# A change to a kernel

A Trainium2 kernel in Tile for eight cores. Each change is traced through the code before it is run; then its result is given, and at the end why.

## The inputs

From the reference program:

~~~python
kernel_name = 'mk_prb_d1_jaxref_r4_178fbd'
_drawn_inputs = setup_float32
def setup_float32(seed: int=0):
    np.random.seed(seed)
    _w = jnp.asarray
    def _L0_attn_setup():
        import jax, jax.numpy as jnp
        import numpy as np
        B, T, DM = (4, 512, 256)
        H, DK, DV = (16, 64, 64)
        key = jax.random.key(0)
        ks = jax.random.split(key, 6)
        s = 0.02
        x = jax.random.normal(ks[0], (B, T, DM), dtype=jnp.float32)
        Wq = jax.random.normal(ks[1], (H, DM, DK), dtype=jnp.float32) * s
        Wk = jax.random.normal(ks[2], (H, DM, DK), dtype=jnp.float32) * s
        Wv = jax.random.normal(ks[3], (H, DM, DV), dtype=jnp.float32) * s
        Wo = jax.random.normal(ks[4], (H * DV, DM), dtype=jnp.float32) * s
        bo = jnp.zeros((DM,), dtype=jnp.float32)
        return {'x': x, 'Wq': Wq, 'Wk': Wk, 'Wv': Wv, 'Wo': Wo, 'bo': bo}
    _L0_attn_in = _L0_attn_setup()
    def _L0_ffn_setup():
        import jax, jax.numpy as jnp
        import numpy as np
        B, S, D = (2, 512, 256)
        I = 128
        E = 16
        TOP_K = 2
        def _mlp(x, wg, wu, wd):
            return jnp.einsum('bsi,id->bsd', jax.nn.silu(x @ wg) * (x @ wu), wd)
        key = jax.random.key(0)
        ks = jax.random.split(key, 10)
        sc_d = 1.0 / np.sqrt(D)
        sc_i = 1.0 / np.sqrt(I)
        return {'x': jax.random.normal(ks[0], (B, S, D), dtype=jnp.float32), 'gate_w': jax.random.normal(ks[1], (D, E), dtype=jnp.float32) * sc_d, 'gate_b': jnp.zeros((E,), dtype=jnp.float32), 'shared_wg': jax.random.normal(ks[2], (D, I), dtype=jnp.float32) * sc_d, 'shared_wu': jax.random.normal(ks[3], (D, I), dtype=jnp.float32) * sc_d, 'shared_wd': jax.random.normal(ks[4], (I, D), dtype=jnp.float32) * sc_i, 'experts_wg': jax.random.normal(ks[5], (E, D, I), dtype=jnp.float32) * sc_d, 'experts_wu': jax.random.normal(ks[6], (E, D, I), dtype=jnp.float32) * sc_d, 'experts_wd': jax.random.normal(ks[7], (E, I, D), dtype=jnp.float32) * sc_i}
    _L0_ffn_in = _L0_ffn_setup()
    _d = {'L0_attn_x': _L0_attn_in['x'], 'L0_attn_Wq': _L0_attn_in['Wq'], 'L0_attn_Wk': _L0_attn_in['Wk'], 'L0_attn_Wv': _L0_attn_in['Wv'], 'L0_attn_Wo': _L0_attn_in['Wo'], 'L0_attn_bo': _L0_attn_in['bo'], 'L0_ffn_gate_w': _L0_ffn_in['gate_w'], 'L0_ffn_gate_b': _L0_ffn_in['gate_b'], 'L0_ffn_shared_wg': _L0_ffn_in['shared_wg'], 'L0_ffn_shared_wu': _L0_ffn_in['shared_wu'], 'L0_ffn_shared_wd': _L0_ffn_in['shared_wd'], 'L0_ffn_experts_wg': _L0_ffn_in['experts_wg'], 'L0_ffn_experts_wu': _L0_ffn_in['experts_wu'], 'L0_ffn_experts_wd': _L0_ffn_in['experts_wd']}
    _x0 = _d['L0_attn_x']
    _d['L0_attn_x'] = jax.random.normal(jax.random.fold_in(jax.random.key(0), 1), (16, 512, 256), dtype=_x0.dtype)
    del _x0
    return _d
def setup_float32(seed=0):
    import zlib
    import numpy as np
    out = dict(_drawn_inputs(seed))
    spreads = {'L0_attn_bo': (0.0, 0.379), 'L0_ffn_gate_b': (0.0, 0.1)}
    factors = {'L0_attn_Wq': 8.0, 'L0_attn_Wk': 8.0, 'L0_attn_Wv': 5.061, 'L0_attn_Wo': 5.084}
    for name, (base, spread) in spreads.items():
        noise = np.random.default_rng([zlib.crc32(name.encode()), seed]).standard_normal(out[name].shape)
        drawn = base * np.exp(spread * noise) if base else spread * noise
        out[name] = jnp.asarray(drawn.astype(out[name].dtype))
    for name, factor in factors.items():
        out[name] = (out[name] * factor).astype(out[name].dtype)
    return out
def setup_inputs():
    return {k: jnp.asarray(v).astype(jnp.bfloat16) for k, v in setup_float32(0).items()}
~~~

## The kernel

This version passes the check below.

~~~python
import contextlib
from concourse import bass, mybir
from concourse.libnrt import (
    PhysicalAddress,
    get_dma_mask_from_physical,
    logical_to_physical_core_id,
)
BF = mybir.dt.bfloat16
F32 = mybir.dt.float32
U32 = mybir.dt.uint32
I32 = mybir.dt.int32
ACTF = mybir.ActivationFunctionType
ALU = mybir.AluOpType
AX = mybir.AxisListType
ET = mybir.EngineType
_SH = ("core_a", "core_b", "hbm")
def input_shard_spec():
    return {"L0_attn_x": (_SH, None, None)}
def _mask_from(src_logical, dst_logical, node):
    s = logical_to_physical_core_id(src_logical, node, trn_type="TRN2")
    d = logical_to_physical_core_id(dst_logical, node, trn_type="TRN2")
    return get_dma_mask_from_physical(s, d), d
def kernel(tc, ins, outs):
    nc = tc.nc
    x_d = ins["L0_attn_x"]
    out_d = outs[0]
    pid = nc.sync.partition_id()
    NT = 8
    D = 256
    H = 16
    DK = 64
    E = 16
    I = 128
    NM = 32
    NP = 4
    with contextlib.ExitStack() as ctx:
        ent = ctx.enter_context
        const = ent(tc.sbuf_pool(name="const", bufs=1))
        big = ent(tc.sbuf_pool(name="big", bufs=1))
        wk = ent(tc.sbuf_pool(name="wk", bufs=2))
        ptp = ent(tc.sbuf_pool(name="ptp", bufs=4))
        ps_s = ent(tc.psum_pool(name="ps_s", bufs=2))
        ps_g = ent(tc.psum_pool(name="ps_g", bufs=2))
        ps_c = ent(tc.psum_pool(name="ps_c", bufs=2))
        scr_x = tc.dram_tile([NM * 128, D], BF, name="scr_x")
        scr_y = tc.dram_tile([NM * 128, D], BF, name="scr_y")
        x_sb = big.tile([128, NT, D], BF, name="x_sb")
        for b in range(2):
            nc.sync.dma_start(
                out=x_sb[:, 4 * b : 4 * b + 4, :],
                in_=x_d[b, :, :].rearrange("(j p) d -> p j d", p=128),
            )
        wq = big.tile([128, 2, H, DK], BF, name="wq")
        wkk = big.tile([128, 2, H, DK], BF, name="wkk")
        wv = big.tile([128, H, 2, DK], BF, name="wv")
        def wload(wt, nm, h0, h1):
            src = ins["L0_attn_" + nm][h0:h1, :, :].rearrange("h (p c) k -> p h c k", p=128)
            if nm == "Wv":
                nc.sync.dma_start(out=wt[:, h0:h1], in_=src)
            else:
                for c in range(2):
                    nc.sync.dma_start(out=wt[:, c, h0:h1], in_=src[:, :, c])
        wload(wkk, "Wk", 0, 8)
        wload(wq, "Wq", 0, 8)
        gw = const.tile([128, 2, E], BF, name="gw")
        nc.sync.dma_start(out=gw[:], in_=ins["L0_ffn_gate_w"][:, :].rearrange("(p c) e -> p c e", p=128))
        gb = const.tile([128, E], BF, name="gb")
        nc.sync.dma_start(out=gb[:], in_=ins["L0_ffn_gate_b"][None, :].to_broadcast([128, E]))
        wload(wv, "Wv", 0, 8)
        wload(wv, "Wv", 8, 16)
        wload(wkk, "Wk", 8, 16)
        wload(wq, "Wq", 8, 16)
        bo = const.tile([128, D], BF, name="bo")
        nc.sync.dma_start(out=bo[:], in_=ins["L0_attn_bo"][None, :].to_broadcast([128, D]))
        zt = const.tile([128, 2048], BF, name="zt")
        nc.gpsimd.memset(zt[:], 0.0)
        for g in range(4):
            nc.sync.dma_start(out=scr_x[g * 1024 : (g + 1) * 1024, :].rearrange("(p j) d -> p (j d)", p=128), in_=zt[:])
        wg = big.tile([128, E + 1, 2, I], BF, name="wg")
        wu = big.tile([128, E + 1, 2, I], BF, name="wu")
        wd = big.tile([128, E + 1, D], BF, name="wd")
        for h in range(2):
            es = slice(8 * h, 8 * h + 8)
            nc.sync.dma_start(out=wg[:, es], in_=ins["L0_ffn_experts_wg"][es, :, :].rearrange("e (p c) i -> p e c i", p=128))
            nc.sync.dma_start(out=wu[:, es], in_=ins["L0_ffn_experts_wu"][es, :, :].rearrange("e (p c) i -> p e c i", p=128))
        nc.sync.dma_start(out=wg[:, E], in_=ins["L0_ffn_shared_wg"][:, :].rearrange("(p c) i -> p c i", p=128))
        nc.sync.dma_start(out=wu[:, E], in_=ins["L0_ffn_shared_wu"][:, :].rearrange("(p c) i -> p c i", p=128))
        nc.sync.dma_start(out=wd[:, E], in_=ins["L0_ffn_shared_wd"][:, :])
        nc.sync.dma_start(out=wd[:, 0:E], in_=ins["L0_ffn_experts_wd"][:, :, :].rearrange("e i d -> i e d"))
        wo = big.tile([128, 8, D], BF, name="wo")
        nc.sync.dma_start(out=wo[:], in_=ins["L0_attn_Wo"][:, :].rearrange("(c p) d -> p c d", p=128))
        warm = const.tile([128, 1], F32, name="warm")
        nc.vector.memset(warm[:], 1.0)
        epst = const.tile([128, 1], F32, name="epst")
        nc.vector.memset(epst[:], 1e-5)
        nc.scalar.activation(warm[:], warm[:], ACTF.Sqrt)
        ident = const.tile([128, 128], BF, name="ident")
        nc.gpsimd.memset(ident[:], 0.0)
        nc.gpsimd.affine_select(out=ident[:], in_=ident[:], compare_op=ALU.not_equal, fill=1.0, base=0, pattern=[[-1, 128]], channel_multiplier=1)
        iota16 = const.tile([128, E], F32, name="iota16")
        nc.gpsimd.iota(iota16[:], pattern=[[1, E]], base=0, channel_multiplier=0, allow_small_or_imprecise_dtypes=True)
        kthr = const.tile([128, 8], F32, name="kthr")
        nc.gpsimd.iota(kthr[:], pattern=[[128, 8]], base=0, channel_multiplier=0, allow_small_or_imprecise_dtypes=True)
        iotam = const.tile([1, NM], F32, name="iotam")
        nc.gpsimd.iota(iotam[:], pattern=[[1, NM]], base=0, channel_multiplier=0, allow_small_or_imprecise_dtypes=True)
        ones = const.tile([128, 128], BF, name="ones")
        nc.gpsimd.memset(ones[:], 1.0)
        onef = const.tile([128, E], F32, name="onef")
        nc.gpsimd.memset(onef[:], 1.0)
        ltri = const.tile([128, 128], BF, name="ltri")
        nc.gpsimd.affine_select(out=ltri[:], in_=ones[:], compare_op=ALU.is_gt, fill=0.0, base=0, pattern=[[1, 128]], channel_multiplier=-1)
        vx = big.tile([128, NT, H, DK + 1], BF, name="vx")
        nc.gpsimd.memset(vx[:, :, :, DK : DK + 1], 1.0)
        st = const.tile([128, NT, 6], F32, name="st")
        mv = const.tile([128, NT, 2], F32, name="mv")
        rstd = const.tile([128, NT], F32, name="rstd")
        xn = big.tile([128, NT, D], BF, name="xn")
        xnT = big.tile([128, 2, NT * 128], BF, name="xnT")
        for b in range(2):
            for t in range(4 * b, 4 * b + 4):
                nc.vector.bn_stats(st[:, t, :], x_sb[:, t, :])
                nc.vector.bn_aggr(mv[:, t, :], st[:, t, :])
            sl = slice(4 * b, 4 * b + 4)
            nc.scalar.activation(rstd[:, sl], mv[:, sl, 1], ACTF.Sqrt, bias=epst[:])
            nc.vector.reciprocal(rstd[:, sl], rstd[:, sl])
            for t in range(4 * b, 4 * b + 4):
                nc.vector.tensor_scalar(xn[:, t, :], x_sb[:, t, :], mv[:, t, 0:1], rstd[:, t : t + 1], ALU.subtract, ALU.mult)
            for c in range(2):
                tp = ps_g.tile([128, 512], BF, name="tp", tag="g")
                for j in range(4):
                    nc.tensor.transpose(tp[:, j * 128 : (j + 1) * 128], xn[:, 4 * b + j, c::2], ident[:])
                nc.vector.tensor_copy(xnT[:, c, b * 512 : (b + 1) * 512], tp[:])
        nc.scalar.activation(warm[:], rstd[:, 4:5], ACTF.Exp)
        lg = ps_g.tile([128, NT, E], F32, name="lg", tag="g")
        for t in range(NT):
            for c in range(2):
                nc.tensor.matmul(lg[:, t, :], xnT[:, c, t * 128 : (t + 1) * 128], gw[:, c, :], start=(c == 0), stop=(c == 1))
        sg = const.tile([128, NT, E], F32, name="sg")
        nc.vector.tensor_tensor(sg[:], lg[:], gb[:].unsqueeze(1).to_broadcast([128, NT, E]), ALU.add)
        nc.scalar.activation(sg[:], sg[:], ACTF.Exp, scale=-1.0)
        nc.vector.tensor_scalar(sg[:], sg[:], 1.0, None, ALU.add)
        nc.vector.reciprocal(sg[:], sg[:])
        mx = const.tile([128, NT, 8], F32, name="mx")
        ix = const.tile([128, NT, 8], U32, name="ix")
        for t in range(NT):
            nc.vector.max(mx[:, t, :], sg[:, t, :])
            nc.vector.max_index(ix[:, t, :], mx[:, t, :], sg[:, t, :])
        ixf = const.tile([128, 2, NT], F32, name="ixf")
        nc.vector.tensor_copy(ixf[:].rearrange("p k t -> p t k"), ix[:, :, 0:2])
        sm = const.tile([128, NT], F32, name="sm")
        nc.vector.tensor_tensor(sm[:], mx[:, :, 0], mx[:, :, 1], ALU.add)
        nc.vector.reciprocal(sm[:], sm[:])
        wtop = const.tile([128, NT, 2], F32, name="wtop")
        nc.vector.tensor_tensor(wtop[:], mx[:, :, 0:2], sm[:].unsqueeze(2).to_broadcast([128, NT, 2]), ALU.mult)
        oh = const.tile([128, 2, NT, E], F32, name="oh")
        nc.vector.tensor_tensor(
            oh[:].rearrange("p k t e -> p (k t) e"),
            iota16[:].unsqueeze(1).to_broadcast([128, 2 * NT, E]),
            ixf[:].rearrange("p k t -> p (k t)").unsqueeze(2).to_broadcast([128, 2 * NT, E]),
            ALU.is_equal,
        )
        mm = const.tile([128, NT, E], BF, name="mm")
        nc.vector.tensor_tensor(mm[:], oh[:, 0], oh[:, 1], ALU.add)
        rk = ps_c.tile([128, NT + 1, E], F32, name="rk", tag="c")
        for t in range(NT):
            for u in range(t):
                nc.tensor.matmul(rk[:, t, :], ones[:], mm[:, u, :], start=(u == 0), stop=False)
            nc.tensor.matmul(rk[:, t, :], ltri[:], mm[:, t, :], start=(t == 0), stop=True)
        for u in range(NT):
            nc.tensor.matmul(rk[:, NT, :], ones[:], mm[:, u, :], start=(u == 0), stop=(u == NT - 1))
        ce = const.tile([128, E, 8], F32, name="ce")
        nc.vector.tensor_tensor(ce[:], rk[:, NT, :].unsqueeze(2).to_broadcast([128, E, 8]), kthr[:].unsqueeze(1).to_broadcast([128, E, 8]), ALU.is_gt)
        cnt = const.tile([128, E], F32, name="cnt")
        nc.vector.tensor_reduce(cnt[:], ce[:], axis=AX.X, op=ALU.add)
        endc = const.tile([128, E], F32, name="endc")
        nc.vector.tensor_tensor_scan(endc[:], onef[:], cnt[:], 0.0, ALU.mult, ALU.add)
        nc.vector.tensor_tensor(cnt[:], endc[:], cnt[:], ALU.subtract)
        posb = const.tile([128, NT, E], F32, name="posb")
        nc.vector.scalar_tensor_tensor(posb[:], cnt[:].unsqueeze(1).to_broadcast([128, NT, E]), 128.0, rk[:, 0:NT, :], ALU.mult, ALU.add)
        nc.vector.tensor_tensor(oh[:], oh[:], posb[:].unsqueeze(1).to_broadcast([128, 2, NT, E]), ALU.mult)
        slf = const.tile([128, 2, NT], F32, name="slf")
        nc.vector.tensor_reduce(slf[:], oh[:], axis=AX.X, op=ALU.add)
        slot = const.tile([128, 2, NT], U32, name="slot")
        nc.vector.tensor_copy(slot[:], slf[:])
        te = const.tile([1, NM, E], F32, name="te")
        nc.vector.tensor_tensor(te[:], endc[0:1, :].unsqueeze(1).to_broadcast([1, NM, E]), iotam[:].unsqueeze(2).to_broadcast([1, NM, E]), ALU.is_le)
        tef = const.tile([1, NM], F32, name="tef")
        nc.vector.tensor_reduce(tef[:], te[:], axis=AX.X, op=ALU.add)
        tei = const.tile([1, NM], I32, name="tei")
        nc.vector.tensor_scalar(tei[:], tef[:], float(E - 1), None, ALU.min)
        prev = []
        for t in range(NT):
            for k in range(2):
                i = nc.gpsimd.indirect_dma_start(
                    out=scr_x[:, :],
                    out_offset=bass.IndirectOffsetOnAxis(ap=slot[:, k, t : t + 1], axis=0),
                    in_=xn[:, t, :],
                    in_offset=None,
                )
                for q in prev:
                    tc.declare_no_dep(i.ins, q.ins, reason="rows of two scatters are distinct slots")
                prev.append(i)
        res = big.tile([128, NT, D], F32, name="res")
        for t in range(NT):
            nc.gpsimd.tensor_tensor(res[:, t, :], x_sb[:, t, :], xn[:, t, :], ALU.add)
            nc.gpsimd.tensor_tensor(res[:, t, :], res[:, t, :], bo[:], ALU.add)
        ctxT = big.tile([128, 8, NT * 128], BF, name="ctxT")
        osb = big.tile([128, NT, D], BF, name="osb")
        gath = big.tile([128, 8, NT, D], BF, name="gath")
        def vproj(b):
            for j in range(4):
                t = 4 * b + j
                for hf in range(2):
                    vp = ps_g.tile([128, 512], F32, name="vp", tag="g")
                    for c in range(2):
                        nc.tensor.matmul(vp[:], xnT[:, c, t * 128 : (t + 1) * 128], wv[:, hf * 8 : hf * 8 + 8, c, :], start=(c == 0), stop=(c == 1))
                    nc.scalar.copy(vx[:, t, hf * 8 : hf * 8 + 8, 0:DK], vp[:].rearrange("p (h k) -> p h k", k=DK))
        def qkproj(b, qd):
            bs = slice(b * 512, (b + 1) * 512)
            kT = wk.tile([128, 2, 512], BF, name="kT")
            qT = wk.tile([128, 2, 512], BF, name="qT")
            for k in range(2):
                p = 2 * qd + k
                for dst, w in ((kT, wkk), (qT, wq)):
                    pp = ps_g.tile([128, 512], F32, name="pp", tag="g")
                    for c in range(2):
                        nc.tensor.matmul(pp[:], w[:, c, 2 * p : 2 * p + 2, :], xnT[:, c, bs], start=(c == 0), stop=(c == 1))
                    if dst is kT:
                        nc.scalar.copy(dst[:, k, :], pp[:])
                    else:
                        nc.vector.tensor_copy(dst[:, k, :], pp[:])
            return kT, qT
        def scores(kT, qT, k, i, out_ap_of, q0):
            for hh in range(2):
                pr = slice(64 * hh, 64 * hh + 64)
                nc.tensor.matmul(out_ap_of(hh), kT[pr, k, i * 128 : (i + 1) * 128], qT[pr, k, q0:512])
        def mask(pt, o):
            nc.gpsimd.affine_select(out=pt[:, :, o : o + 128], in_=pt[:, :, o : o + 128], compare_op=ALU.is_ge, fill=0.0, base=0, pattern=[[0, 2], [1, 128]], channel_multiplier=-1)
        def sc_exp(kT, qT):
            pts = {}
            for k in range(2):
                sA = ps_s.tile([128, 2, 512], F32, name="sA", tag="s")
                scores(kT, qT, k, 0, lambda hh: sA[:, hh, :], 0)
                pA = ptp.tile([128, 2, 512], BF, name="pA")
                nc.scalar.activation(pA[:], sA[:], ACTF.Exp, scale=0.125)
                mask(pA, 0)
                sB = ps_s.tile([128, 2, 512], F32, name="sB", tag="s")
                scores(kT, qT, k, 1, lambda hh: sB[:, hh, 0:384], 128)
                scores(kT, qT, k, 3, lambda hh: sB[:, hh, 384:512], 384)
                pB = ptp.tile([128, 2, 512], BF, name="pB")
                nc.scalar.activation(pB[:], sB[:], ACTF.Exp, scale=0.125)
                for o in (0, 384):
                    mask(pB, o)
                pts[k, 0] = (pA, 0)
                pts[k, 1] = (pB, -128)
                pts[k, 3] = (pB, 0)
            sC = ps_s.tile([128, 2, 512], F32, name="sC", tag="s")
            for k in range(2):
                scores(kT, qT, k, 2, lambda hh: sC[:, hh, k * 256 : k * 256 + 256], 256)
            pC = ptp.tile([128, 2, 512], BF, name="pC")
            nc.scalar.activation(pC[:], sC[:], ACTF.Exp, scale=0.125)
            for o in (0, 256):
                mask(pC, o)
            pts[0, 2] = (pC, -256)
            pts[1, 2] = (pC, 0)
            return pts
        def pv(b, qd, pts):
            p0 = 2 * qd
            cs = wk.tile([128, 4, 4, DK], BF, name="cs")
            rc = wk.tile([128, 4, 4], F32, name="rc")
            for j in range(4):
                cp = ps_c.tile([128, 4, DK + 1], F32, name="cp", tag="c")
                for k in range(2):
                    for hh in range(2):
                        for i in range(j + 1):
                            pt, off = pts[k, i]
                            nc.tensor.matmul(
                                cp[:, 2 * k + hh, :],
                                pt[:, hh, off + j * 128 : off + (j + 1) * 128],
                                vx[:, 4 * b + i, 2 * (p0 + k) + hh, :],
                                start=(i == 0),
                                stop=(i == j),
                            )
                nc.vector.reciprocal(rc[:, j, :], cp[:, :, DK])
                nc.vector.tensor_tensor(cs[:, j], cp[:, :, 0:DK], rc[:, j, :].unsqueeze(2).to_broadcast([128, 4, DK]), ALU.mult)
            ct = ps_c.tile([128, 2, 4, 128], BF, name="ct", tag="c")
            for k in range(2):
                for j in range(4):
                    nc.tensor.transpose(ct[:, k, j, :], cs[:, j, 2 * k : 2 * k + 2, :], ident[:])
            nc.vector.tensor_copy(ctxT[:, p0 : p0 + 2, b * 512 : (b + 1) * 512], ct[:].rearrange("p k j q -> p k (j q)"))
        hTs = big.tile([128, NT * 128], BF, name="hTs")
        def glu(gp, up, dst):
            th = wk.tile([128, 512], F32, name="th")
            nc.scalar.activation(th[:], gp[:], ACTF.Tanh, scale=0.5)
            hg = wk.tile([128, 512], F32, name="hg")
            nc.vector.scalar_tensor_tensor(hg[:], th[:], 1.0, gp[:], ALU.add, ALU.mult)
            nc.vector.scalar_tensor_tensor(dst, hg[:], 0.5, up[:], ALU.mult, ALU.mult)
        def shared(b):
            bs = slice(b * 512, (b + 1) * 512)
            gp = ps_g.tile([128, 512], F32, name="gp", tag="g")
            for c in range(2):
                nc.tensor.matmul(gp[:], wg[:, E, c, :], xnT[:, c, bs], start=(c == 0), stop=(c == 1))
            up = ps_g.tile([128, 512], F32, name="up", tag="g")
            for c in range(2):
                nc.tensor.matmul(up[:], wu[:, E, c, :], xnT[:, c, bs], start=(c == 0), stop=(c == 1))
            glu(gp, up, hTs[:, bs])
        def moe_group(g):
            xe = wk.tile([128, 4, D], BF, name="xe", bufs=3)
            nc.sync.dma_start(out=xe[:], in_=scr_x[g * 512 : (g + 1) * 512, :].rearrange("(j p) d -> p j d", p=128))
            tp = ps_c.tile([128, 2, 512], BF, name="xt", tag="c")
            for c in range(2):
                for j in range(4):
                    nc.tensor.transpose(tp[:, c, j * 128 : (j + 1) * 128], xe[:, j, c::2], ident[:])
            xeT = wk.tile([128, 2, 512], BF, name="xeT")
            nc.vector.tensor_copy(xeT[:], tp[:])
            _, ev = nc.values_load_multi_w_load_instructions(
                tei[0:1, 4 * g : 4 * g + 4], engines=[ET.PE], min_val=0, max_val=E - 1,
                skip_runtime_bounds_check_because="a count of at most 16 clamped to 15 when written",
            )
            gp = ps_g.tile([128, 512], F32, name="gp", tag="g")
            up = ps_g.tile([128, 512], F32, name="up", tag="g")
            for w, ps in ((wg, gp), (wu, up)):
                for j in range(4):
                    js = slice(j * 128, (j + 1) * 128)
                    for c in range(2):
                        nc.tensor.matmul(ps[:, js], w[:, bass.ds(ev[j], 1), c, :], xeT[:, c, js], start=(c == 0), stop=(c == 1))
            hT = wk.tile([128, 512], BF, name="hT")
            glu(gp, up, hT[:])
            ysb = wk.tile([128, 4, D], BF, name="ysb")
            for m in range(2):
                yp = ps_c.tile([128, 2, D], F32, name="yp", tag="c")
                for u in range(2):
                    j = 2 * m + u
                    nc.tensor.matmul(yp[:, u, :], hT[:, j * 128 : (j + 1) * 128], wd[:, bass.ds(ev[j], 1), :])
                if m:
                    nc.vector.tensor_copy(ysb[:, 2 * m : 2 * m + 2, :], yp[:])
                else:
                    nc.scalar.copy(ysb[:, 2 * m : 2 * m + 2, :], yp[:])
            nc.sync.dma_start(out=scr_y[g * 512 : (g + 1) * 512, :].rearrange("(j p) d -> p j d", p=128), in_=ysb[:])
        def combine(b):
            for t in range(4 * b, 4 * b + 4):
                for k in range(2):
                    yg = wk.tile([128, D], BF, name="yg", bufs=8)
                    nc.gpsimd.indirect_dma_start(
                        out=yg[:],
                        out_offset=None,
                        in_=scr_y[:, :],
                        in_offset=bass.IndirectOffsetOnAxis(ap=slot[:, k, t : t + 1], axis=0),
                    )
                    nc.vector.scalar_tensor_tensor(res[:, t, :], yg[:], wtop[:, t, k : k + 1], res[:, t, :], ALU.mult, ALU.add)
        def outp(b):
            for j in range(4):
                t = 4 * b + j
                ts = slice(t * 128, (t + 1) * 128)
                op = ps_c.tile([128, D], F32, name="op", tag="c")
                nc.tensor.matmul(op[:], hTs[:, ts], wd[:, E, :], start=True, stop=False)
                for p in range(8):
                    nc.tensor.matmul(op[:], ctxT[:, p, ts], wo[:, p, :], start=False, stop=(p == 7))
                nc.vector.tensor_tensor(osb[:, t, :], op[:], res[:, t, :], ALU.add)
        def own_store(t0, n):
            b = t0 // 4
            j0 = t0 % 4
            dst = out_d[b, j0 * 128 : (j0 + n) * 128, :].rearrange("(j p) d -> p j d", p=128)
            nc.sync.dma_start(out=dst, in_=osb[:, t0 : t0 + n, :], cond=pid == 0, cond_hint=False)
        def send(cc, k):
            n = NT // NP
            sl = slice(k * n, (k + 1) * n)
            for arm in tc.SwitchCoreId([ET.Pool], n=256):
                rank = arm.logical % 8
                base = arm.logical - rank
                if rank:
                    mask, dphys = _mask_from(arm.logical, base, arm.node_id_4)
                    pa = PhysicalAddress.from_phys(dphys, node_id=arm.node_id_4)
                    cc.remote_dma(
                        gath[:, rank, sl, :],
                        osb[:, sl, :],
                        remote_sem=cc.sems[k],
                        pid=pa.pnc,
                        routing_id=pa.rid,
                        dma_engine_mask=mask,
                    )
                else:
                    if k == 0:
                        cc.wait_entry_barrier(synchronizes=[gath[:]])
                    tot = 0
                    for r in range(1, 8):
                        tot += bin(_mask_from(base + r, base, arm.node_id_4)[0]).count("1")
                    cc.wait_inc(cc.sems[k], tot, acquire=[gath[:, :, sl, :]])
        def gstore(k):
            n = NT // NP
            t0 = k * n
            b = t0 // 4
            j0 = t0 % 4
            for r in range(1, 8):
                dst = out_d[2 * r + b, j0 * 128 : (j0 + n) * 128, :].rearrange("(j p) d -> p j d", p=128)
                nc.sync.dma_start(out=dst, in_=gath[:, r, t0 : t0 + n, :], cond=pid == 0, cond_hint=False)
        with tc.collective(replica_groups=[list(range(8))], shared_outs=[gath[:]], sems=NP) as cc:
            units = [(b, qd) for b in range(2) for qd in range(4)]
            live = {}
            def front(n):
                b, qd = units[n]
                kT, qT = qkproj(b, qd)
                live[n] = sc_exp(kT, qT)
            def finish(b):
                outp(b)
                for k in (2 * b, 2 * b + 1):
                    own_store(2 * k, 2)
                    send(cc, k)
                    gstore(k)
            front(0)
            vproj(0)
            gi = 0
            for n in range(8):
                if n + 1 < 8:
                    front(n + 1)
                    if n + 1 == 4:
                        vproj(1)
                pv(units[n][0], units[n][1], live.pop(n))
                if n == 2:
                    shared(0)
                    shared(1)
                if n >= 3 and gi < 8:
                    for _ in range(3):
                        if gi < 8:
                            moe_group(gi)
                            gi += 1
                if n == 5:
                    combine(0)
                    combine(1)
                    finish(0)
            finish(1)
~~~

## The check

Each version is built for the chip and then run in the instruction-level simulator with its race detector on. The run must end, and the outputs must be finite and agree with the reference within bounds. A version can fail by a data race, a semaphore race, a deadlock, NaN or inf, wrong values, a read of memory that it has not written, or a refusal by the build. The simulator fills memory that was never written with NaN and refuses most reads of bytes that still belong to an earlier tile. Tile gives a tile its slot at its first write; tiles of one tag take their slots in the order in which the code first writes them, while other ready work may be reordered; a deadlock over slots is found when the kernel is built. The race detector takes semaphore waits and drains, with what follows from them, as order. Queue order serves between TensorE's matmuls and transposes, except in the row-tile case below; on another engine it does not order a compute instruction's write after an earlier compute instruction's read, whatever the distance. It also counts as data races, when nothing orders them, two engines on one PSUM bank and 32-partition quadrant, reads included; two matmuls from different row tiles of one tiling mode into one bank and quadrant; and two Pool instructions in which different Q7 cores both read or both write the same 16 partitions, the cores being counted from each operand's start partition. A wait on an engine's compute instruction covers its earlier compute instructions. Most reads of SBUF or PSUM bytes last written under another tensor's name are refused, padding included.

## Change 1, to the kernel above

~~~diff
--- before.py
+++ after.py
@@ -40,15 +40,14 @@
         wk = ent(tc.sbuf_pool(name="wk", bufs=2))
         ptp = ent(tc.sbuf_pool(name="ptp", bufs=4))
         ps_s = ent(tc.psum_pool(name="ps_s", bufs=2))
-        ps_g = ent(tc.psum_pool(name="ps_g", bufs=2))
-        ps_c = ent(tc.psum_pool(name="ps_c", bufs=2))
+        ps_g = ent(tc.psum_pool(name="ps_g", bufs=4))
         scr_x = tc.dram_tile([NM * 128, D], BF, name="scr_x")
         scr_y = tc.dram_tile([NM * 128, D], BF, name="scr_y")
         x_sb = big.tile([128, NT, D], BF, name="x_sb")
-        for b in range(2):
+        for b, j0, n in ((0, 0, 2), (0, 2, 2), (1, 0, 4)):
             nc.sync.dma_start(
-                out=x_sb[:, 4 * b : 4 * b + 4, :],
-                in_=x_d[b, :, :].rearrange("(j p) d -> p j d", p=128),
+                out=x_sb[:, 4 * b + j0 : 4 * b + j0 + n, :],
+                in_=x_d[b, j0 * 128 : (j0 + n) * 128, :].rearrange("(j p) d -> p j d", p=128),
             )
         wq = big.tile([128, 2, H, DK], BF, name="wq")
         wkk = big.tile([128, 2, H, DK], BF, name="wkk")
@@ -73,7 +72,7 @@
         bo = const.tile([128, D], BF, name="bo")
         nc.sync.dma_start(out=bo[:], in_=ins["L0_attn_bo"][None, :].to_broadcast([128, D]))
         zt = const.tile([128, 2048], BF, name="zt")
-        nc.gpsimd.memset(zt[:], 0.0)
+        nc.vector.memset(zt[:], 0.0)
         for g in range(4):
             nc.sync.dma_start(out=scr_x[g * 1024 : (g + 1) * 1024, :].rearrange("(p j) d -> p (j d)", p=128), in_=zt[:])
         wg = big.tile([128, E + 1, 2, I], BF, name="wg")
@@ -111,6 +110,9 @@
         nc.gpsimd.affine_select(out=ltri[:], in_=ones[:], compare_op=ALU.is_gt, fill=0.0, base=0, pattern=[[1, 128]], channel_multiplier=-1)
         vx = big.tile([128, NT, H, DK + 1], BF, name="vx")
         nc.gpsimd.memset(vx[:, :, :, DK : DK + 1], 1.0)
+        for _ in range(40):
+            wp = ps_g.tile([128, 128], F32, name="wp", tag="g")
+            nc.tensor.matmul(wp[:], ident[:], ident[:])
         st = const.tile([128, NT, 6], F32, name="st")
         mv = const.tile([128, NT, 2], F32, name="mv")
         rstd = const.tile([128, NT], F32, name="rstd")
@@ -161,7 +163,7 @@
         )
         mm = const.tile([128, NT, E], BF, name="mm")
         nc.vector.tensor_tensor(mm[:], oh[:, 0], oh[:, 1], ALU.add)
-        rk = ps_c.tile([128, NT + 1, E], F32, name="rk", tag="c")
+        rk = ps_g.tile([128, NT + 1, E], F32, name="rk", tag="g")
         for t in range(NT):
             for u in range(t):
                 nc.tensor.matmul(rk[:, t, :], ones[:], mm[:, u, :], start=(u == 0), stop=False)
@@ -189,7 +191,7 @@
         tei = const.tile([1, NM], I32, name="tei")
         nc.vector.tensor_scalar(tei[:], tef[:], float(E - 1), None, ALU.min)
         prev = []
-        for t in range(NT):
+        def scatter(t):
             for k in range(2):
                 i = nc.gpsimd.indirect_dma_start(
                     out=scr_x[:, :],
@@ -200,10 +202,6 @@
                 for q in prev:
                     tc.declare_no_dep(i.ins, q.ins, reason="rows of two scatters are distinct slots")
                 prev.append(i)
-        res = big.tile([128, NT, D], F32, name="res")
-        for t in range(NT):
-            nc.gpsimd.tensor_tensor(res[:, t, :], x_sb[:, t, :], xn[:, t, :], ALU.add)
-            nc.gpsimd.tensor_tensor(res[:, t, :], res[:, t, :], bo[:], ALU.add)
         ctxT = big.tile([128, 8, NT * 128], BF, name="ctxT")
         osb = big.tile([128, NT, D], BF, name="osb")
         gath = big.tile([128, 8, NT, D], BF, name="gath")
@@ -225,7 +223,7 @@
                     pp = ps_g.tile([128, 512], F32, name="pp", tag="g")
                     for c in range(2):
                         nc.tensor.matmul(pp[:], w[:, c, 2 * p : 2 * p + 2, :], xnT[:, c, bs], start=(c == 0), stop=(c == 1))
-                    if dst is kT:
+                    if dst is kT and (b or qd == 0):
                         nc.scalar.copy(dst[:, k, :], pp[:])
                     else:
                         nc.vector.tensor_copy(dst[:, k, :], pp[:])
@@ -269,7 +267,7 @@
             cs = wk.tile([128, 4, 4, DK], BF, name="cs")
             rc = wk.tile([128, 4, 4], F32, name="rc")
             for j in range(4):
-                cp = ps_c.tile([128, 4, DK + 1], F32, name="cp", tag="c")
+                cp = ps_g.tile([128, 4, DK + 1], F32, name="cp", tag="g")
                 for k in range(2):
                     for hh in range(2):
                         for i in range(j + 1):
@@ -283,7 +281,7 @@
                             )
                 nc.vector.reciprocal(rc[:, j, :], cp[:, :, DK])
                 nc.vector.tensor_tensor(cs[:, j], cp[:, :, 0:DK], rc[:, j, :].unsqueeze(2).to_broadcast([128, 4, DK]), ALU.mult)
-            ct = ps_c.tile([128, 2, 4, 128], BF, name="ct", tag="c")
+            ct = ps_g.tile([128, 2, 4, 128], BF, name="ct", tag="g")
             for k in range(2):
                 for j in range(4):
                     nc.tensor.transpose(ct[:, k, j, :], cs[:, j, 2 * k : 2 * k + 2, :], ident[:])
@@ -307,7 +305,7 @@
         def moe_group(g):
             xe = wk.tile([128, 4, D], BF, name="xe", bufs=3)
             nc.sync.dma_start(out=xe[:], in_=scr_x[g * 512 : (g + 1) * 512, :].rearrange("(j p) d -> p j d", p=128))
-            tp = ps_c.tile([128, 2, 512], BF, name="xt", tag="c")
+            tp = ps_g.tile([128, 2, 512], BF, name="xt", tag="g")
             for c in range(2):
                 for j in range(4):
                     nc.tensor.transpose(tp[:, c, j * 128 : (j + 1) * 128], xe[:, j, c::2], ident[:])
@@ -328,35 +326,36 @@
             glu(gp, up, hT[:])
             ysb = wk.tile([128, 4, D], BF, name="ysb")
             for m in range(2):
-                yp = ps_c.tile([128, 2, D], F32, name="yp", tag="c")
+                yp = ps_g.tile([128, 2, D], F32, name="yp", tag="g")
                 for u in range(2):
                     j = 2 * m + u
                     nc.tensor.matmul(yp[:, u, :], hT[:, j * 128 : (j + 1) * 128], wd[:, bass.ds(ev[j], 1), :])
-                if m:
-                    nc.vector.tensor_copy(ysb[:, 2 * m : 2 * m + 2, :], yp[:])
-                else:
-                    nc.scalar.copy(ysb[:, 2 * m : 2 * m + 2, :], yp[:])
+                nc.scalar.copy(ysb[:, 2 * m : 2 * m + 2, :], yp[:])
             nc.sync.dma_start(out=scr_y[g * 512 : (g + 1) * 512, :].rearrange("(j p) d -> p j d", p=128), in_=ysb[:])
-        def combine(b):
-            for t in range(4 * b, 4 * b + 4):
-                for k in range(2):
-                    yg = wk.tile([128, D], BF, name="yg", bufs=8)
-                    nc.gpsimd.indirect_dma_start(
-                        out=yg[:],
-                        out_offset=None,
-                        in_=scr_y[:, :],
-                        in_offset=bass.IndirectOffsetOnAxis(ap=slot[:, k, t : t + 1], axis=0),
-                    )
-                    nc.vector.scalar_tensor_tensor(res[:, t, :], yg[:], wtop[:, t, k : k + 1], res[:, t, :], ALU.mult, ALU.add)
+        acc = big.tile([128, NT, D], F32, name="acc")
+        def combine(t):
+            yg = wk.tile([128, 2, D], BF, name="yg", bufs=4)
+            for k in range(2):
+                nc.gpsimd.indirect_dma_start(
+                    out=yg[:, k, :],
+                    out_offset=None,
+                    in_=scr_y[:, :],
+                    in_offset=bass.IndirectOffsetOnAxis(ap=slot[:, k, t : t + 1], axis=0),
+                )
+            nc.vector.tensor_scalar(acc[:, t, :], yg[:, 0, :], wtop[:, t, 0:1], None, ALU.mult)
+            nc.vector.scalar_tensor_tensor(acc[:, t, :], yg[:, 1, :], wtop[:, t, 1:2], acc[:, t, :], ALU.mult, ALU.add)
         def outp(b):
             for j in range(4):
                 t = 4 * b + j
                 ts = slice(t * 128, (t + 1) * 128)
-                op = ps_c.tile([128, D], F32, name="op", tag="c")
-                nc.tensor.matmul(op[:], hTs[:, ts], wd[:, E, :], start=True, stop=False)
+                op = ps_g.tile([128, D], F32, name="op", tag="g")
+                nc.tensor.matmul(op[:], ident[:], x_sb[:, t, :], start=True, stop=False)
+                nc.tensor.matmul(op[:], ident[:], xn[:, t, :], start=False, stop=False)
+                nc.tensor.matmul(op[:], ones[0:1, :], bo[0:1, :], start=False, stop=False)
+                nc.tensor.matmul(op[:], hTs[:, ts], wd[:, E, :], start=False, stop=False)
                 for p in range(8):
                     nc.tensor.matmul(op[:], ctxT[:, p, ts], wo[:, p, :], start=False, stop=(p == 7))
-                nc.vector.tensor_tensor(osb[:, t, :], op[:], res[:, t, :], ALU.add)
+                nc.vector.tensor_tensor(osb[:, t, :], op[:], acc[:, t, :], ALU.add)
         def own_store(t0, n):
             b = t0 // 4
             j0 = t0 % 4
@@ -409,8 +408,11 @@
                     gstore(k)
             front(0)
             vproj(0)
-            gi = 0
+            plan = {3: (0, 1, 2), 4: (3, 4, 5), 5: (6, 7)}
             for n in range(8):
+                if n < 4:
+                    scatter(2 * n)
+                    scatter(2 * n + 1)
                 if n + 1 < 8:
                     front(n + 1)
                     if n + 1 == 4:
@@ -419,13 +421,13 @@
                 if n == 2:
                     shared(0)
                     shared(1)
-                if n >= 3 and gi < 8:
-                    for _ in range(3):
-                        if gi < 8:
-                            moe_group(gi)
-                            gi += 1
+                for g in plan.get(n, ()):
+                    moe_group(g)
                 if n == 5:
-                    combine(0)
-                    combine(1)
+                    for t in range(4):
+                        combine(t)
                     finish(0)
+                if n == 6:
+                    for t in range(4, 8):
+                        combine(t)
             finish(1)
~~~

### Trace

1. The hunks, in order.
 - Pools: `ps_c` goes and `ps_g` gets `bufs=4`.
 - `x_sb` is loaded by three DMAs instead of two.
 - The `zt` memset moves from Pool to Vector.
 - 40 `wp` matmuls are added under tag `g`.
 - `rk`, `cp`, `ct`, `xt`, `yp` and `op` move from tag `c` to tag `g`.
 - The scatter loop becomes `scatter(t)`, called two at a time for `n < 4`.
 - `res` and its Pool adds go.
 - The kT copy moves to Vector for b=0, qd=1..3.
 - Both `yp` copies go to Scalar.
 - `combine` is per t, with `yg` [128, 2, D] in 4 slots and a new `acc`.
 - `outp` adds x, xn and bo by three matmuls and then adds `acc`.
 - `plan` sets the moe groups; the combines split between n=5 and n=6.

2. PSUM space. `sA` is 2*512*4 = 4096 B, two banks, times 2 slots: 4 banks. Tag `g` is one bank times 4. The largest `g` tiles are [128, 512] F32, `xt` at 2*512*2 = 2048 B, `ct` at 2*4*128*2 = 2048 B and `yp` at 2*256*4 = 2048 B. `rk` is 9*16*4 = 576 B and `cp` is 4*65*4 = 1040 B. The total is 8 banks, which fits exactly. In SBUF, `acc` replaces `res` at 8 KiB, and `yg` goes from 8*512 to 4*1024 B: no growth.

3. Input load. The triples (0,0,2), (0,2,2), (1,0,4) write tiles 0:2, 2:4 and 4:8 from rows 0:256 and 256:512 of batch 0 and rows 0:512 of batch 1. Every byte of `x_sb` is written once, with the same (j p) mapping as before.

4. `nc.vector.memset(zt[:], 0.0)` precedes the four DMAs that read `zt`. It writes SBUF bf16, which Vector may do, and Tile makes each DMA wait on it.

5. Warm-up. `nc.tensor.matmul(wp[:], ident[:], ident[:])` reads `ident` after its memset and `affine_select`. `wp` is never read; can its slot stay held? Its only accessor is the matmul, so a release depends on that alone. Trips 0..3 take the four slots, trip 4 takes the first again, and trip 39 ends the run. The next `g` tile, `tp`, gets a slot after that. Its bytes are all rewritten (4*128 columns) before the copy reads them, so no `wp` data is read.

6. One tag for everything: is there a slot cycle? Once the four slots are taken, a tile needs the release of a tile earlier in code order. `lg` is released by the `sg` add. `rk` is released by `posb`, whose input `cnt` comes from `rk` itself.
 In `pv`, each `cp` is released by Vector before `ct` needs `cs`. The operands `pts` come from `ps_s`, and `vx` from earlier `vp` tiles.
 In `moe_group` the sequence is `xt`, `gp`, `up`, `yp`, `yp`. `gp` and `up` are released by `glu`, which needs nothing later; `yp` needs `hT`, and its slot can be the one `xt` left.

7. The same question for `op`. Its first write now needs only x, so four `op` tiles can hold all four slots while waiting for `acc`. For b=0 they need `acc` tiles 0..3, `hTs` from n=2 and `ctxT` from n=0..3. `acc` needs `scr_y` of groups 0..7, every one of which is written earlier in code (n=3, 4, 5). First writes follow code order, so no `op` holds a slot before those groups' `yp` tiles have theirs. All waits point backward and no cycle forms. The front at n=6 merely waits.

8. Accumulation flags. `op` has `start=True` on the x matmul, then xn, bo and hTs with `start=False`, then p=0..7, with stop at p=7. Its bank holds no other open group. The first matmul writes all 128 partitions by 256 columns, so the later ones add everywhere. In `rk` the groups run one after another; a later start clears bits but not data, as the Trainium skill's PSUM page says, and finished sums stay.

9. The bias matmul: `ones[0:1, :]` by `bo[0:1, :]`. Contraction is 1, the output is [128, 256], and each row equals bo. Both operands are bf16 on partition 0 and written earlier (Pool memset, DMA). Could it be a row tile against the K=128 matmuls in that bank? It sits in row group 0, which the full-array matmuls before and after also use. The collision rule concerns different row tiles of one tiling mode; a full-height matmul has no second row tile in its mode. The TensorE page states that matmuls start and end in program order. No two disjoint row tiles meet in this bank: `scores` uses rows 0 and 64, but writes `ps_s` with hh in separate banks. This closes, with a little doubt about how the detector classifies a one-row matmul.

10. The value of `op`: identity times bf16 x and xn is exact, and sums are fp32. The old `res` was x + xn + bo plus two weighted gathers. The new one is those three in PSUM plus `acc` = w0*y0 + w1*y1. The sum is the same up to fp32 rounding order. No remaining line names `res`.

11. Scatter placement. At n=0 tiles 0 and 1 go out, at n=3 tiles 6 and 7, all 16 before `moe_group(0)`, which follows `pv` at n=3. `prev` lives outside the function, so each scatter still declares no dependency on all earlier ones. Dependencies on the zero-fill DMAs and of the `xe` loads on the scatters are not waived. `xn` and `slot` have no later writer. Does rank or position matter inside `tc.collective`? Indirect DMAs already ran there, in `combine`.

12. Pool queue: scatters now follow the masks of `front(0)` in the code. Those masks need `sA`, not the scatters. Nothing on Pool waits for a later Pool instruction. The removed Pool adds took no waits anyone needs, because their result is gone.

13. `combine(t)`. Gathers write `yg[:, 0, :]` and `yg[:, 1, :]`, disjoint halves, before Vector reads them. `tensor_scalar(acc, yg0, wtop[:, t, 0:1], None, mult)` first writes `acc`, with an fp32 pointer scalar; the second op reads `acc` elementwise in place. All operands start at partition 0, so no quadrant mismatch arises. With 4 slots, t=4 reuses t=0's slot after Vector's reads.

14. Gathers t=4..7 come after `send(cc, 0)` and `send(cc, 1)` in the code. On rank 0 Pool waits in `wait_inc` for the peers. Peers' sends of pieces 0 and 1 read only their own `osb` and need none of rank 0's gathers, so they arrive, and then rank 0 goes on. Masks of the front at n=6 already stood after the sends in the code. How the builder balances Pool DMA counts across the arms is unseen.

15. Copies. kT on Vector and `yp` on Scalar read PSUM and write SBUF, legal for both; Tile orders them per bank. `plan` covers groups 0..7 once each. `finish(1)` comes after `acc` 4..7 at n=6 and `pv` at n=7.

16. Weighing: no fault stands. The riskiest access is the one-row bias matmul into the shared `op` bank, closed by its row group overlapping its neighbours' and by TensorE's program order. Next is the merged tag, closed by every release depending only on earlier tiles. The forecast is a pass.

Verdict before the run: it passes the check (chance of passing: 88 in 100).

### Result

The version passed the check.

## Why change 1 passed

A near version read memory that it had not written, or went out of bounds:

~~~text
concourse.bass_interp.WorkerFailure: Worker process crashed during simulation: 1 (exit code 1), 2 (exit code 1), 3 (exit code 1), 4 (exit code 1), 5 (exit code 1), 6 (exit code 1), 7 (exit code 1), 8 (exit code 1)
Worker 1 raised RuntimeError: Attempt to read data for sbuf tensor zt_141 (id: 13) accessed memory that's uninitialized
(The other workers' errors are in this exception's `raised`, and on stderr.)
~~~

From that version to this one:

~~~diff
--- before.py
+++ after.py
@@ -73,4 +73,5 @@
         nc.sync.dma_start(out=bo[:], in_=ins["L0_attn_bo"][None, :].to_broadcast([128, D]))
         zt = const.tile([128, 2048], BF, name="zt")
+        nc.vector.memset(zt[:], 0.0)
         for g in range(4):
             nc.sync.dma_start(out=scr_x[g * 1024 : (g + 1) * 1024, :].rearrange("(p j) d -> p (j d)", p=128), in_=zt[:])
@@ -108,5 +109,4 @@
         ltri = const.tile([128, 128], BF, name="ltri")
         nc.gpsimd.affine_select(out=ltri[:], in_=ones[:], compare_op=ALU.is_gt, fill=0.0, base=0, pattern=[[1, 128]], channel_multiplier=-1)
-        nc.gpsimd.memset(zt[:], 0.0)
         vx = big.tile([128, NT, H, DK + 1], BF, name="vx")
         nc.gpsimd.memset(vx[:, :, :, DK : DK + 1], 1.0)
~~~

The place that could most easily break is the zero fill of `scr_x`. Four DMAs, `for g in range(4)`, read `zt` and clear all 4096 rows, and `nc.vector.memset(zt[:], 0.0)` stands directly above them. Tile builds its dependencies from the order in which the code writes the accesses, so a read waits only for writes already written down. With the memset first, each DMA has a read-after-write wait on it.

The near version had `nc.gpsimd.memset(zt[:], 0.0)` below the `ltri` select, after those DMAs. There it can at most be a later write that waits for the reads. Its message, "data for sbuf tensor zt_141 (id: 13) accessed memory that's uninitialized", names that tensor; the reader is one of the four DMAs, since the code has no other reader of `zt`. The message gives the uninitialized read; the ordering rule is Tile's. Moving the memset from Pool to Vector needs nothing more, since Tile adds the semaphore across engines.

The other risks also close. PSUM holds 4 banks for `ps_s` and 4 for `ps_g`. In `op`, the only `start=True` is on the x matmul, so xn, the bias, `hTs` and the eight `ctxT` products accumulate.

On a chip. No chip run of this version is shown, and a pass in the simulator leaves that open.

The trace in hindsight. The forecast was right. Step 4 decided the point that the near version got wrong: it put the memset before its four readers and closed on Tile's wait.

Step 14 is false in "On rank 0 Pool waits in `wait_inc` for the peers". By default `cc.wait_inc` executes nothing and holds no engine; it declares a count, and later accesses to the acquired `gath` slices, here the reads in `gstore`, wait for it. The gathers for t=4..7 were therefore not held back there.

The pass settles step 9's doubt about the one-row bias matmul for the detector, and step 6's slot question at build. Step 14 also rested on an unseen part, how the builder treats the arms; the run ended without complaint.

To carry over. When the initialising write of a Tile buffer is moved or changes engine, check that it still stands in the code above every reader, such as the DMAs from `zt`. Tile orders a read only after writes that precede it in the code.
